# A change to a kernel

A Trainium2 kernel in raw Bass. Each change is traced through the code before it is run; then its result is given, and at the end why.

## The inputs

From the reference program:

~~~python
kernel_name = 'mk_vit_tower_postln_d1_tok_img768_r4_0dd60a'
~~~

The reference program's inputs, by name, type and shape:

~~~text
x: float32 [64, 224, 224, 3]
L0_tok_W: float32 [768, 192]
L0_tok_b: float32 [192]
L0_tok_class_token: float32 [192]
L0_tok_pos_emb: float32 [197, 192]
L0_attn_w_attn: float32 [192, 576]
L0_attn_b_attn: float32 [576]
L0_attn_w_proj: float32 [192, 192]
L0_attn_b_proj: float32 [192]
L0_ffn_Wg: float32 [192, 8]
L0_ffn_W1: float32 [8, 192, 1024]
L0_ffn_W2: float32 [8, 512, 192]
~~~

## The kernel

This version passes the check below. Parts that the changes do not touch are left out, as marked.

~~~python
from contextlib import ExitStack
import concourse.bass as bass
from concourse import mybir
F32 = mybir.dt.float32
F32R = mybir.dt.float32r
F16 = mybir.dt.float16
BF16 = mybir.dt.bfloat16
I32 = mybir.dt.int32
U32 = mybir.dt.uint32
ALU = mybir.AluOpType
ACT = mybir.ActivationFunctionType
AX = mybir.AxisListType
P = 128
B, T, C = 64, 197, 192
N = B * T
NH, HD = 12, 16
KT = 768 // P
C2 = C - P
NPAIR = B // 2
TI = T + 1
TP = 2 * TI
T1 = TI - P
STEPS = NH
NSTEP = NPAIR * STEPS
E, K2 = 8, 2
# ... lines 26 to 29 left out
NSLOT = E * K2 * SEG
# ... lines 31 to 34 left out
VW = HD + 1
HM = HID // P
WCOLS = 2 * 2 * HID + HM * C
NWORDS = 256
TRIES = 3
# ... lines 40 to 53 stand in the diff
    names = [n for _, _, n, _ in PIECES]
    upto = names.index(before) if before else len(names)
    return sum(1 for _, st, _, b in PIECES[:upto] if b == bank and st in stages)
def uses_before(i, bank):
    if isinstance(i, int):
        return sum(uses(bank, stages_of(n)) for n in range(i))
# ... lines 60 to 64 left out
        for par in range(2):
# ... lines 66 to 68 left out
def wait(eng, sem, value):
    if not (isinstance(value, int) and value <= 0):
        eng.wait_ge(sem, value)
class Words:
    def __init__(self, eng, words):
        self.eng, self.words, self.n = eng, words, 0
    def wait(self, *waits):
        for sem, value in waits:
            wait(self.eng, sem, value)
        self.n += 1
        w = self.words
        self.eng.tensor_tensor(w[:, self.n:self.n + 1], w[:, 0:1], w[:, 0:1], ALU.add)
def is_step(n):
    return not isinstance(n, int) or 0 <= n < NSTEP
class Banks:
    def __init__(self, i, stages, full, drained):
        self.i, self.stages, self.full, self.drained = i, stages, full, drained
        self.bank = {name: b for _, _, name, b in PIECES}
# ... lines 87 to 91 left out
    def wait_free(self, eng, name):
        wait(eng, self.drained[self.bank[name]], self.count(name))
    def wait_full(self, eng, name):
        wait(eng, self.full[self.bank[name]], self.count(name) + 1)
    def is_drained(self, name):
        return self.drained[self.bank[name]], self.count(name) + 1
    def wait_drained(self, eng, name):
        wait(eng, *self.is_drained(name))
class Chain:
    def __init__(self, eng, sem, base):
        self.eng, self.sem, self.base, self.n = eng, sem, base, 0
# ... lines 103 to 105 left out
    def sync(self):
        wait(self.eng, *self.last())
    def last(self):
        return self.sem, self.base + self.n
def repeat(ap, n):
    s = list(ap.shape)
    return ap.unsqueeze(1).broadcast_to([s[0], n] + s[1:])
def attention_block(nc, d):
    with ExitStack() as ctx:
        def sb(name, shape, dt):
            return ctx.enter_context(nc.sbuf_tensor(name, shape, dt))
        def sem(name):
            return ctx.enter_context(nc.semaphore(name))
        wtok_hi, wtok_lo = (sb(n, [P, KT, 2 * P], F32R) for n in ("wtok_hi", "wtok_lo"))
# ... lines 120 to 125 left out
        addend = sb("addend", [P, 2, TI], F32)
# ... lines 127 to 129 left out
        ident = sb("ident", [P, P], F32)
# ... lines 131 to 136 left out
        zeros = sb("zeros", [P, C], F32)
        word_v, word_p = sb("word_v", [1, NWORDS], F32), sb("word_p", [1, NWORDS], F32)
        x = [sb(f"x{n}", [P, KT, TP], F32) for n in range(2)]
        x_hi, x_lo = (sb(n, [P, KT, TP], F32R) for n in ("x_hi", "x_lo"))
        ht = [sb(f"ht{n}", [P, TP], F32) for n in range(2)]
        h0_hi, h0_lo, h1 = (sb(n, [P, TP], F32R) for n in ("h0_hi", "h0_lo", "h1"))
# ... lines 143 to 152 left out
        rmax = [sb(f"rmax{n}", [P, 2, 2], F32) for n in range(2)]
        maxrow = [sb(f"maxrow{n}", [2, TI], F32R) for n in range(2)]
        p32 = [sb(f"p32_{n}", [P, 2, TI + T1], F32) for n in range(2)]
        p_hi = [sb(f"p_hi{n}", [P, 2, TI + T1], F16) for n in range(2)]
        p_lo = [sb(f"p_lo{n}", [P, 2, TI + T1], F16) for n in range(2)]
# ... lines 158 to 165 left out
        xt0, xt1 = sb("xt0", [P, TP], F32), sb("xt1", [C2, TP], F32)
        logit, top = sb("logit", [P, 4, E], F32), sb("top", [P, 4, E], F32)
        topi = sb("topi", [P, 4, E], U32)
        idf, rank, over, sl = (sb(n, [P, 4, K2], F32) for n in ("idf", "rank", "over", "sl"))
        slot = [sb(f"slot{n}", [P, 4, K2], I32) for n in range(2)]
        oh = sb("oh", [P, 4, K2, E], F32)
        ohb, acc = sb("ohb", [P, 4, K2 * E], BF16), sb("acc", [P, 5, K2 * E], BF16)
        pos, po = sb("pos", [P, 4, K2 * E], F32), sb("po", [P, 4, K2 * E], F32)
        carry = sb("carry", [P, K2 * E], F32)
# ... lines 175 to 181 stand in the diff
        s_whi, s_set = sem("weights_hi"), sem("buffers_set")
        s_blank, s_clear = sem("blank_ready"), sem("dram_cleared")
        full = [sem("general0_full"), sem("general1_full")]
        drained = [sem("general0_drained"), sem("general1_drained")]
# ... lines 186 to 191 stand in the diff
        s_d2, s_d3 = sem("vector_step2"), sem("vector_step3")
        s_s, s_m = sem("scores_full"), sem("max_ready")
        s_mt, s_mrow = sem("max_turned"), sem("max_row_ready")
        s_st, s_exp = sem("turned_scores_full"), sem("exp_ready")
        s_mask, s_phi, s_plo = sem("p_masked"), sem("p_hi_ready"), sem("p_lo_ready")
        s_pv, s_pvt, s_y = sem("pv_full"), sem("pv_taken"), sem("y_ready")
# ... lines 198 to 203 left out
        loads = [(wg0, "wg0"), (wg1, "wg1"), (bqk, "bqk"),
                 (bvp, "bvp"), (postab, "pos"), (biastab, "bias"), (selb, "sel"),
                 (row2b, "row2"), (ident, "ident"), (masks, "masks"), (iota8, "iota8"),
                 (kbase, "kbase"), (valid, "valid"), (tid, "tid")]
# ... lines 208 to 214 stand in the diff
            part = [vs[par][:, :, :, c, 0:HD] for c in range(3)]
            return (part, vh[par][:, :, 0:C].rearrange("p t (h e) -> p t h e", e=HD),
                    vrest[:].rearrange("p t (h e) -> p t h e", e=HD))
        block = ctx.enter_context(nc.Block())
        @block.sync
        def _(sp):
            sp.dma_start(wtok, d["wtok"]).then_inc(s_w, 16)
            sp.dma_start(raw, d["raw"]).then_inc(s_w, 16)
            for dst, name in loads:
# ... lines 224 to 233 stand in the diff
                    for n, (im, hf, _, _) in enumerate(TILES):
                        sp.dma_start(d["x1"][bass.ds(p * (2 * T) + (im * T + hf * P), REAL[n]), :],
                                     pay[par][0:REAL[n], n, 2:2 + C]).then_inc(s_st1[par], 16)
# ... lines 237 to 242 stand in the diff
                             (acc, 0.0), (carry, 0.0), (zeros, 0.0), (p32[0], 0.0), (p32[1], 0.0),
                             (pay[0], 0.0), (pay[1], 0.0), (vs[0], 0.0), (vs[1], 0.0), (blank, 0.0),
                             (word_v, 0.0), (word_p, 0.0)):
                pool.memset(t[:], value).then_inc(s_set, 1)
# ... lines 247 to 252 left out
            def x_rest(p, q, k):
                pool.wait_ge(s_xhi, p * KT + (k + 1))
                pool.tensor_tensor(x_lo[:, k], x[q][:, k], x_hi[:, k].bitcast(F32), ALU.subtract)\
                    .then_inc(s_xlo, 1)
# ... lines 257 to 260 left out
            def body(i, turn, par, stages):
                for s in range(STEPS):
                    n = (i - 1) * STEPS + s - 2
                    if (2 in stages or s < 2) and is_step(n):
                        b = s % 2
                        words.wait((s_exp, n + 1))
# ... lines 267 to 275 left out
                    if s < 8 and 4 in stages:
                        p, o = i - 3, 1 - par
                        t, k = s // 2, s % 2
                        if s == 0:
                            words.wait((s_clear, 16 * NCLEAR), (s_slot, p + 1))
                        first = 2 if k == 0 else 0
                        pool.indirect_dma_start(
                            d["lists"][:, :],
                            bass.IndirectOffsetOnAxis(ap=slot[o][0:REAL[t], t, k:k + 1], axis=0),
                            pay[o][0:REAL[t], t, first:first + ROW], None,
                            bounds_check=NSLOT - 1, oob_is_err=False).then_inc(s_sc[o], 16)
# ... lines 287 to 293 stand in the diff
                    if s in XSTEPS and 1 in stages:
                        x_rest(i + 1, 1 - par, s - XSTEPS[0])
                if 1 in stages:
                    part, v3, r3 = v_parts(par)
                    pool.wait_ge(s_vhi, i * 2 + 1)
                    pool.tensor_tensor(r3, v3, part[0], ALU.subtract).then_inc(s_vstep, 1)
                    pool.wait_ge(s_vhi, i * 2 + 2)
                    pool.tensor_tensor(part[2], r3, part[1], ALU.subtract).then_inc(s_vsplit, 1)
            run_bodies(pool, body)
            for par in range(2):
                pool.wait_ge(s_sc[par], NPAIR // 2 * 8 * 16)
        @block.scalar
        def _(act):
            act.wait_ge(s_blank, 2)
            act.wait_ge(s_set, SETS)
            for e in range(E):
                for k in range(K2):
                    at = (e * K2 + k) * SEG
                    dst = d["lists"][at:at + SEG, :].rearrange("(p a t) c -> p a (t c)", p=P, t=TRIES)
                    src = blank[:, k].rearrange("p t c -> p (t c)")
                    act.dma_start(dst, repeat(src, SEG // P // TRIES)).then_inc(s_clear, 16)
# ... lines 315 to 318 left out
            act.activation(sel[:].rearrange("p a b -> p (a b)"), selb[:], ACT.Copy).then_inc(s_const, 1)
# ... lines 320 to 326 left out
            act.activation(wtok_hi[:], wtok, ACT.Copy).then_inc(s_whi, 1)
            def x_round(q, k):
                act.activation(x_hi[:, k], x[q][:, k], ACT.Copy).then_inc(s_xhi, 1)
            act.wait_ge(s_x[0], 16)
            for k in range(KT):
                x_round(0, k)
            def twice(dst, src):
                return act.activation(dst[:].rearrange("p t (a b) -> p t a b", a=2),
                                      src[:, :, P:C].unsqueeze(2).broadcast_to([P, 4, 2, C2]), ACT.Copy)
            def hi_pair(g, name, dst, sem_):
                g.wait_full(act, name)
                act.activation(dst, G[g.bank[name]][:, 0:TP], ACT.Copy).then_inc(sem_, 1)
            def body(i, turn, par, stages):
                g = body_at(i)
                for s in range(STEPS):
# ... lines 342 to 348 stand in the diff
                        act.wait_ge(s_st, n - 1)
                        wait(act, s_plo, n - 3)
# ... lines 351 to 363 stand in the diff
                        elif name[:2] == "QK":
                            t = int(name[2:])
                            g.wait_full(act, name)
                            act.activation(qk_hi[t][:], src[:, 0:TP], ACT.Identity,
                                           bias=bqk[:, t:t + 1]).then_inc(s_hi1, 1)
                        elif name[:2] == "SL" and int(name[2:]) % 2 == 0:
# ... lines 370 to 372 left out
                            act.activation(dst[par][:, 2 * (q // 4) + q % 2, :], src[:, 0:TP], ACT.Copy)\
                                .then_inc(drained[g.bank[name]], 1)
                        elif name == "TR0":
                            g.wait_full(act, name)
                            act.activation(xt0[:], src[:, 0:TP], ACT.Copy)\
                                .then_inc(drained[g.bank[name]], 1)
                        elif name == "TR1":
                            g.wait_full(act, name)
                            act.activation(xt1[:], src[0:C2, 0:TP], ACT.Copy)\
                                .then_inc(drained[g.bank[name]], 1)
                        elif name == "RT":
                            act.wait_ge(s_dif, i - 1)
                            act.activation(ex[:], dif[:], ACT.Exp).then_inc(s_ex, 1)
                    if s == 3 and 3 in stages:
                        act.wait_ge(s_y, (i - 1) * 2)
                        twice(y_twice, y32[par]).then_inc(s_ytwice, 1)
                    if (2 in stages or s < 2) and is_step(n - 2):
                        act.wait_ge(s_mask, n * 2 - 2)
                        wait(act, s_pv, n - 3)
                        act.activation(p_hi[s % 2][:], p32[s % 2][:], ACT.Copy).then_inc(s_phi, 1)
# ... lines 393 to 399 stand in the diff
                    part, v3, r3 = v_parts(par)
                    g.wait_drained(act, "V2")
                    g.wait_drained(act, "V3")
                    act.activation(part[0], v3, ACT.Copy).then_inc(s_vhi, 1)
                    act.wait_ge(s_vstep, i + 1)
                    act.activation(part[1], r3, ACT.Copy).then_inc(s_vhi, 1)
# ... lines 406 to 408 left out
        def _(pe):
# ... lines 410 to 412 left out
            def turned(g, name, src, first, width=P):
                g.wait_free(pe, name)
                b = g.bank[name]
                for t, (_, _, col, rows) in enumerate(TILES):
                    mm = pe.transpose(G[b][0:width, col:col + rows],
                                      src[0:rows, t, first:first + width], ident[0:rows, 0:rows])
                mm.then_inc(full[b], 1)
            def five(out, lhs, rhs):
# ... lines 421 to 426 stand in the diff
                for s in range(STEPS):
                    n = (i - 1) * STEPS + s
                    im, j = s // 6, s % 6
                    c0 = im * TI
                    if 2 in stages:
                        if s == 0:
                            body_at(i - 1).wait_drained(pe, "SL10")
                            body_at(i - 1).wait_drained(pe, "SL11")
                        wait(pe, s_m, n)
                        for hh in range(2):
                            hp = slice(64 * hh, 64 * hh + 64)
# ... lines 438 to 440 left out
                            pe.matmul(S[0:T1, hh, P:P + TI], qs[pb][hp, j, c0 + P:c0 + TI],
                                      ks[pb][hp, j, c0:c0 + TI], start=True, stop=False)
                            mm = pe.matmul(S[0:T1, hh, 2 * P:2 * P + T1], identb[0:T1, 0:T1],
                                           maskb[0:T1, 0:T1], start=False, stop=True)
                        mm.then_inc(s_s, 1)
                    if (2 in stages or s < 1) and is_step(n - 1):
# ... lines 447 to 454 stand in the diff
                        im2, j2 = s2 // 6, s2 % 6
                        cc, b2 = im2 * TI, (pb if s >= 2 else par)
                        row = maxrow[s % 2]
                        pe.wait_ge(s_mrow, n - 1)
                        wait(pe, s_exp, n - 2)
                        for hh in range(2):
                            hp = slice(64 * hh, 64 * hh + 64)
                            pe.matmul(ST[:, hh, 0:TI], ks[b2][hp, j2, cc:cc + P],
                                      qs[b2][hp, j2, cc:cc + TI], start=True, stop=False)
                            pe.matmul(ST[:, hh, 0:TI], row2[:, hh, :], row[:], start=False, stop=True)
                            pe.matmul(ST[0:T1, hh, TI:TI + T1], ks[b2][hp, j2, cc + P:cc + TI],
                                      qs[b2][hp, j2, cc + P:cc + TI], start=True, stop=False)
                            mm = pe.matmul(ST[0:T1, hh, TI:TI + T1], row2[:, hh, 0:T1],
                                           row[:, P:TI], start=False, stop=True)
# ... lines 469 to 487 stand in the diff
                            else:
                                pe.wait_ge(s_ytwice, i - 1)
                                turned(g, name, y_twice, 0)
                        elif name[:2] == "TR":
                            if name == "TR0":
                                pe.wait_ge(s_x1, i - 1)
                                turned(g, name, pay[par], 2)
                            else:
                                turned(g, name, pay[par], 2 + P, C2 + 2)
                        elif name[:2] == "QK":
                            t = int(name[2])
                            if t == 0:
                                pe.wait_ge(s_hlo, (i + 1) * 2)
                            g.wait_free(pe, name)
                            w = slice(t * P, (t + 1) * P)
                            five(G[b][:, 0:TP],
                                 [wa_hi[:, 0, w], wa_hi[:, 0, w], wa_lo[:, 0, w], wa_hi[:, 1, w],
                                  wa_lo[:, 1, w]],
                                 [h0_hi[:], h0_lo[:], h0_hi[:], h1[:], h1[:]]).then_inc(full[b], 1)
                        elif name[:2] == "SL":
# ... lines 508 to 511 left out
                            for part in range(2):
                                mm = pe.matmul(G[b][:, 0:TP], sel[:, 4 * which + 2 * jj + part, :],
                                               (qk_lo if part else qk_hi)[t][:],
                                               start=(part == 0), stop=(part == 1))
                            mm.then_inc(full[b], 1)
                        elif name[0] == "V":
# ... lines 518 to 526 left out
                            pe.matmul(out, h1[:, c], wa_hi[:, 1, w], start=False, stop=True)\
                                .then_inc(full[b], 1)
                        elif name[:2] == "PR":
                            if name == "PR0":
                                g.wait_drained(pe, "TY0")
                                g.wait_drained(pe, "TY1")
                            g.wait_free(pe, name)
                            for hf in range(2):
                                _, _, col, rows = TILES[2 * int(name[2]) + hf]
                                c = slice(col, col + rows)
                                mm = five(G[b][0:rows, hf * C:(hf + 1) * C],
# ... lines 538 to 540 left out
                            mm.then_inc(full[b], 1)
                        elif name == "LG":
                            g.wait_drained(pe, "TR0")
                            g.wait_drained(pe, "TR1")
                            g.wait_free(pe, name)
                            for t, (_, _, col, rows) in enumerate(TILES):
                                o = G[b][0:rows, t * E:(t + 1) * E]
                                pe.matmul(o, xt0[:, col:col + rows], wg0[:], start=True, stop=False)
                                mm = pe.matmul(o, xt1[:, col:col + rows], wg1[:], start=False, stop=True)
                            mm.then_inc(full[b], 1)
                        elif name == "RT":
                            pe.wait_ge(s_dif, i - 1)
                            g.wait_free(pe, name)
                            w = 4 * K2 * E
                            pe.matmul(G[b][:, 0:w], onesb, acc[:, 0:4].rearrange("p a b -> p (a b)"),
                                      start=True, stop=False)
                            pe.matmul(G[b][:, 0:w], lowb, ohb[:].rearrange("p a b -> p (a b)"),
# ... lines 558 to 563 stand in the diff
                        b3, q = (pb if s >= 3 else par), (s - 3) % 2
                        pe.wait_ge(s_plo, n - 2)
                        wait(pe, s_pvt, n - 3)
                        if s3 == 0:
                            pe.wait_ge(s_vsplit, i - (0 if s >= 3 else 1))
                        for hh in range(2):
                            hd = 2 * j3 + hh
                            v0 = vs[b3][:, 2 * im3, hd].rearrange("p a b -> p (a b)")
                            v1 = vs[b3][0:T1, 2 * im3 + 1, hd].rearrange("p a b -> p (a b)")
                            o0 = PV[:, hh * 3 * VW:(hh + 1) * 3 * VW]
                            o1 = PV[0:T1, P + hh * 3 * VW:P + (hh + 1) * 3 * VW]
                            pe.matmul(o0, p_hi[q][:, hh, 0:P], v0, start=True, stop=False)
                            pe.matmul(o0, p_lo[q][:, hh, 0:P], v0, start=False, stop=True)
                            pe.matmul(o1, p_hi[q][:, hh, P:TI], v0, start=True, stop=False)
                            pe.matmul(o1, p_lo[q][:, hh, P:TI], v0, start=False, stop=False)
                            pe.matmul(o1, p_hi[q][0:T1, hh, TI:TI + T1], v1, start=False, stop=False)
                            mm = pe.matmul(o1, p_lo[q][0:T1, hh, TI:TI + T1], v1, start=False, stop=True)
                        mm.then_inc(s_pv, 1)
            run_bodies(pe, body)
        @block.vector
        def _(dve):
            dve.wait_ge(s_w, 16 * (len(loads) + 2))
            dve.tensor_tensor(addend[:], postab[:], biastab[:], ALU.add).then_inc(s_const, 1)
# ... lines 587 to 589 left out
            dve.tensor_tensor(wa_lo[:].rearrange("p a b -> p (a b)"), raw[:, 0:a],
                              wa_hi[:].rearrange("p a b -> p (a b)").bitcast(F32), ALU.subtract)
            dve.tensor_tensor(wp_lo[:].rearrange("p a b -> p (a b)"), raw[:, a:],
                              wp_hi[:].rearrange("p a b -> p (a b)").bitcast(F32), ALU.subtract)\
                .then_inc(s_wsplit, 1)
            dve.wait_ge(s_vhset, 1)
            dve.wait_ge(s_set, SETS)
            dve.wait_ge(s_const, READY)
            words = Words(dve, word_v)
# ... lines 599 to 604 stand in the diff
                p = i - 2
                ch = Chain(dve, s_d3, p * D3)
                pb = pay[par]
                for s in range(STEPS):
                    n = (i - 1) * STEPS + s
                    if 2 in stages:
                        dve.wait_ge(s_s, n + 1)
                        wait(dve, s_mt, n - 1)
                        q = s % 2
                        dve.tensor_reduce(rmax[q][:, 0, :], S[:, :, 0:P], AX.X, ALU.max, negate=True)
                        dve.tensor_reduce(rmax[q][0:T1, 1, :], S[0:T1, :, P:P + TI], AX.X, ALU.max,
                                          negate=True).then_inc(s_m, 1)
# ... lines 617 to 632 stand in the diff
                            rest(src, hi, lo, every if k == 0 else upper).then_inc(drained[b], 1)
                        elif name[:2] == "QK":
                            t = int(name[2])
                            dve.wait_ge(s_hi1, i * 5 + (t + 3))
                            dve.scalar_tensor_tensor(
                                out=qk_lo[t][:], in0=src[:, 0:TP], scalar=bqk[:, t:t + 1],
                                in1=qk_hi[t][:].bitcast(F32), op0=ALU.add, op1=ALU.subtract)\
                                .then_inc(drained[b], 1)
                        elif name[:2] == "SL" and int(name[2:]) % 2 == 1:
# ... lines 642 to 644 left out
                            dve.tensor_copy(dst[par][:, 2 * (q // 4) + q % 2, :], src[:, 0:TP])\
                                .then_inc(drained[b], 1)
                        elif name[0] == "V":
                            g.wait_full(dve, name)
                            wait(dve, s_vsplit, i - 1)
                            t = int(name[1])
                            rows = TILES[t][3]
                            dve.tensor_tensor(vh[par][0:rows, t, :], src[0:rows, 0:2 * C],
                                              bvp[0:rows, :], ALU.add).then_inc(drained[b], 1)
                        elif name[:2] == "PR":
# ... lines 655 to 661 left out
                            ins.then_inc(drained[b], 1)
                            if name == "PR1":
                                g.wait_drained(dve, "PR0")
                                g.wait_drained(dve, "PR1")
# ... lines 666 to 668 left out
                                words.wait(ch.last())
# ... lines 670 to 675 left out
                        elif name == "LG":
# ... lines 677 to 680 left out
                            dve.tensor_copy(dst[0:T1, :, 1], lv[0:T1, :, 1]).then_inc(drained[b], 1)
                            words.wait(g.is_drained("LG"))
# ... lines 683 to 685 left out
                            words.wait(ch.last())
# ... lines 687 to 705 left out
                        elif name == "RT":
# ... lines 707 to 712 left out
                            dve.tensor_tensor(carry[:], src[:, w:w + K2 * E], carry[:], ALU.add)\
                                .then_inc(drained[b], 1)
# ... lines 715 to 726 left out
                            ch.mark(dve.tensor_tensor(slot[par][:], sl[:], over[:], ALU.add))
                            dve.wait_ge(s_ex, p + 1)
                            ch.mark(dve.tensor_scalar(den[:], ex[:], 1.0, None, ALU.add))
                            ch.sync()
                            ch.mark(dve.reciprocal(pb[:, :, C + 2], den[:]))
                            ch.mark(dve.tensor_copy(pb[:, :, C + 3], tid[:]))
                            ch.mark(dve.tensor_scalar(pb[:, :, 1], tid[:], float(N), None, ALU.add))
                            ch.sync()
                            ch.mark(dve.tensor_scalar(tid[:], tid[:], float(2 * T), None, ALU.add))
# ... lines 736 to 745 stand in the diff
                            dve.wait_ge(s_sc[par], (turn - 1) * 8 * 16)
                        dve.wait_ge(s_rstd, p + 1)
                        for t in range(4):
                            ins = dve.tensor_scalar(pb[:, t, 2:2 + C], r[:, t, :], mv[:, t, 0:1],
                                                    rstd[:, t:t + 1], ALU.subtract, ALU.mult)
                        ins.then_inc(s_x1, 1)
                    if (2 in stages or s < 2) and is_step(n - 2):
                        q = s % 2
                        dve.wait_ge(s_phi, n - 1)
                        dve.tensor_tensor(p_lo[q][:], p32[q][:], p_hi[q][:], ALU.subtract)\
                            .then_inc(s_plo, 1)
                    if (2 in stages or s < 3) and is_step(n - 3):
                        s3 = (s - 3) % STEPS
                        im3, j3 = s3 // 6, s3 % 6
                        dve.wait_ge(s_pv, n - 2)
                        if j3 == 0:
                            wait(dve, s_y, (i - 1 if s >= 3 else i - 2) * 2 + im3)
                        for hf, rows in ((0, P), (1, T1)):
                            v = PV[0:rows, hf * P:hf * P + 6 * VW]\
                                .rearrange("p (h c d) -> p h d c", h=2, c=3)
                            ins = dve.tensor_reduce(ys[0:rows, hf, 2 * j3:2 * j3 + 2, :], v, AX.X, ALU.add)
                        ins.then_inc(s_pvt, 1)
                        if j3 == 5:
                            y = y32[1 - par if s >= 3 else par]
                            dve.wait_ge(s_pvt, n - 2)
                            done = (i - 1 if s >= 3 else i - 2) * 2 + (im3 + 1)
                            dve.reciprocal(rden[:], ys[:, :, :, HD]).then_inc(s_d2, 1)
                            dve.wait_ge(s_d2, done)
                            for hf in range(2):
                                ins = dve.tensor_tensor(
                                    y[:, 2 * im3 + hf, :].rearrange("p (h e) -> p h e", e=HD),
# ... lines 777 to 782 stand in the diff
    NC2 = 2 * CPE
    W1C = 2 * 2 * HID
    with ExitStack() as ctx:
        def sb(name, shape, dt):
            return ctx.enter_context(nc.sbuf_tensor(name, shape, dt))
        def sem(name):
            return ctx.enter_context(nc.semaphore(name))
        ident = sb("e_ident", [P, P], F32)
# ... lines 791 to 797 left out
        wt = [sb(f"wt{n}", [P, 3], F32) for n in range(4)]
# ... lines 799 to 808 left out
        XT = [ctx.enter_context(nc.psum_tensor(f"XT{n}", [P, 512], F32)) for n in range(2)]
# ... lines 810 to 830 left out
        def parts(j, e):
            cols, to = weight_piece(j)
            src = raw[e][:, cols]
# ... lines 834 to 838 left out
        def _(sp):
            sp.dma_start(ident[:], d["ident"]).then_inc(s_id, 16)
            for e in range(2):
                sp.dma_start(raw[e][:], d["wexp"][e]).then_inc(s_raw[e], 16)
            chunk_rows = d["lists"].rearrange("(n p t) c -> n p t c", p=P, t=3)
            with sp.Fori(0, E // 2) as it:
                for cc in range(NC2):
                    if cc < 2:
                        sp.wait_ge(s_split, it * NC2 + cc if cc else it * NC2)
                    else:
                        sp.wait_ge(s_split, it * NC2 + (cc - 1))
                    sp.dma_start(rows[cc % 2][:], chunk_rows[it * NC2 + cc])\
                        .then_inc(s_rows[cc % 2], 16)
                    if cc % CPE == 2:
                        e = cc // CPE
                        sp.wait_ge(s_wlo, it * 20 + 10 * (e + 1))
                        sp.dma_start(raw[e][:], d["wexp"][it * 2 + (e + 2)]).then_inc(s_raw[e], 16)
        @block.gpsimd
        def _(pool):
# ... lines 858 to 861 left out
            for j in range(10):
                src, hi, _ = parts(j, 0)
                pool.tensor_copy(hi, src).then_inc(s_whi, 1)
            def scatter(it, cc, t):
                n = 3 * cc + t
                words.wait((s_yout, it * (3 * NC2) + (n + 1)))
# ... lines 868 to 872 left out
            def columns_twice(it, cc):
                q, (x0, _, _) = cc % 2, layout(cc)
                words.wait((s_rows[q], it * (NC2 // 2 * 16) + 16 * (cc // 2 + 1)),
# ... lines 876 to 879 left out
            with pool.Fori(0, E // 2) as it:
                columns_twice(it, 0)
                for cc in range(NC2):
# ... lines 883 to 887 left out
                    words.wait((s_ug, it * (4 * NC2) + 4 * cc))
                    src, hi, _ = parts(j, e)
                    pool.tensor_copy(hi, src).then_inc(s_whi, 1)
# ... lines 891 to 895 left out
            for q in range(6):
                pool.wait_ge(s_out[q], 16 * (E // 2) * (NC2 // 2))
        @block.tensor
        def _(pe):
            pe.wait_ge(s_id, 16)
            def turn_rows(it, cc):
# ... lines 902 to 906 left out
                for t in range(3):
                    mm = pe.transpose(XT[1][:, t * P:(t + 1) * P], twice[cc % 2][:, t, :], ident[:])
                mm.then_inc(s_xt, 1)
            def first(it, cc, m):
# ... lines 911 to 919 left out
                for bank, c in ((GT[m % 2], HID + m * P), (UP[m % 2], m * P)):
                    w = slice(c, c + P)
                    for k, (a, b) in enumerate(((w1_hi[e][:, 0, w], x0_hi[q]), (w1_hi[e][:, 0, w], x0_lo[q]),
                                                (w1_lo[e][:, 0, w], x0_hi[q]), (w1_hi[e][:, 1, w], x1[q]),
                                                (w1_lo[e][:, 1, w], x1[q]))):
                        mm = pe.matmul(bank[:, 0:TILE3], a, b[:], start=(k == 0), stop=(k == 4))
                mm.then_inc(s_ug, 1)
            def second(it, cc, t):
# ... lines 928 to 936 left out
                for m in range(HM):
# ... lines 938 to 944 left out
                    if m == HM - 1:
                        mm = wide()
                mm.then_inc(s_y, 1)
# ... lines 948 to 959 left out
        def _(act):
            def rows_hi(it, cc):
                act.wait_ge(s_xt, it * NC2 + (cc + 1))
                act.activation(x0_hi[cc % 2][:], XT[0][:, 0:TILE3], ACT.Copy).then_inc(s_xhi, 1)
                act.activation(x1[cc % 2][:], XT[1][:, 0:TILE3], ACT.Copy).then_inc(s_xhi, 1)
            def y_lo(it, cc, t):
                n = 3 * cc + t
                act.wait_ge(s_y, it * (3 * NC2) + (n + 1))
                act.activation(ylo[n % 2][:], Y[n % 2][:, C:2 * C], ACT.Copy,
                               scale=wt[cc % 4][:, t:t + 1]).then_inc(s_ylo, 1)
            def hidden_hi(it, cc, m):
                act.wait_ge(s_a, it * (4 * NC2) + (4 * cc + m + 1))
                act.activation(a_hi[cc % 2][:, m], a32[m % 2][:], ACT.Copy).then_inc(s_ahi, 1)
# ... lines 973 to 988 left out
        def _(dve):
            def split_piece(k, j, e):
                dve.wait_ge(s_whi, k)
                src, hi, lo = parts(j, e)
                dve.tensor_tensor(lo, src, hi.bitcast(F32), ALU.subtract).then_inc(s_wlo, 1)
            for j in range(10):
                split_piece(j + 1, j, 0)
            def rows_lo(it, cc):
# ... lines 997 to 1008 left out
                dve.tensor_tensor(x1[q][C2:P, :], XT[1][C2:P, 0:TILE3], x1[q][C2:P, :].bitcast(F32),
                                  ALU.subtract).then_inc(s_split, 1)
            def y_out(it, cc, t):
# ... lines 1012 to 1015 left out
                dve.scalar_tensor_tensor(out=yout[q][:], in0=Y[n % 2][:, 0:C], scalar=wt[cc % 4][:, t:t + 1],
                                         in1=ylo[n % 2][:], op0=ALU.mult, op1=ALU.add).then_inc(s_yout, 1)
            def hidden_lo(it, cc, m):
                dve.wait_ge(s_ahi, it * (4 * NC2) + (4 * cc + m + 1))
                dve.tensor_tensor(a_lo[cc % 2][:, m], a32[m % 2][:], a_hi[cc % 2][:, m].bitcast(F32),
                                  ALU.subtract).then_inc(s_alo, 1)
# ... lines 1022 to 1039 left out
def last_block(nc, d, out):
# ... lines 1041 to 1044 left out
    RT = 5
    RP = REST // RT
    assert RP * RT == REST and RP <= P
    with ExitStack() as ctx:
        def sb(name, shape, dt):
            return ctx.enter_context(nc.sbuf_tensor(name, shape, dt))
        def sem(name):
            return ctx.enter_context(nc.semaphore(name))
# ... lines 1053 to 1080 left out
        def _(sp):
            def body(c, turn, q, rows, t):
                wait(sp, s_o, c - (NB - 1))
                for dst, v, ap, f in ((a, x_v, d["x1"], 0), (y0, y0_v, d["y"], 0), (y1, y1_v, d["y"], N)):
                    src = v[c] if rows == P else rest(ap, f)
                    sp.dma_start(dst[q][0:rows, 0:t, :], src).then_inc(s_in[q], 16)
            chunks(sp, body)
        @block.gpsimd
        def _(pool):
# ... lines 1090 to 1092 left out
            def power(c, q, rows, t):
                pool.wait_ge(s_var, c + 1)
                wait(pool, s_o, c - (NB - 1))
                pool.tensor_tensor(rstd[q][0:rows, 0:t], var[q][0:rows, 0:t], half[0:rows, 0:t],
                                   ALU.pow).then_inc(s_rstd, 1)
            def body(c, turn, q, rows, t):
                pool.wait_ge(s_in[q], (turn + 1) * 48)
                pool.tensor_tensor(a[q][0:rows, 0:t], a[q][0:rows, 0:t], y0[q][0:rows, 0:t],
                                   ALU.add).then_inc(s_sum, 1)
# ... lines 1102 to 1106 left out
        def _(dve):
# ... lines 1108 to 1114 left out
            def body(c, turn, q, rows, t):
                dve.wait_ge(s_sum, c + 1)
                dve.tensor_tensor(a[q][0:rows, 0:t], a[q][0:rows, 0:t], y1[q][0:rows, 0:t],
                                  ALU.add).then_inc(s_all, 1)
# ... lines 1119 to 1124 left out
                words.wait((s_stat, c + 1), (s_o, c - (NB - 1)))
# ... lines 1126 to 1134 left out
        def _(act):
            def body(c, turn, q, rows, t):
                wait(act, s_st[q], turn * 16)
# ... lines 1138 to 1156 left out
def kernel(x, L0_tok_W, L0_tok_b, L0_tok_class_token, L0_tok_pos_emb, L0_attn_w_attn,
           L0_attn_b_attn, L0_attn_w_proj, L0_attn_b_proj, L0_ffn_Wg, L0_ffn_W1, L0_ffn_W2):
    import ml_dtypes
    import numpy as np
    import concourse.bacc as bacc
    from concourse.bass_utils import run_bass_kernel_spmd
    f32, bf16 = np.float32, ml_dtypes.bfloat16
# ... lines 1164 to 1172 stand in the diff
        return np.stack([w[:P], np.concatenate([w[P:], w[P:]])], axis=1)
    heads = np.arange(C).reshape(3, 64)
    order = np.concatenate([np.concatenate([g, C + g]) for g in heads] + [2 * C + np.arange(C)])
    wa, ba = np.asarray(L0_attn_w_attn)[:, order], np.asarray(L0_attn_b_attn)[order]
    wp, bp = np.asarray(L0_attn_w_proj), np.asarray(L0_attn_b_proj)
    wa = np.concatenate([wa, np.eye(C, dtype=f32)], axis=1)
    ins["raw"] = np.concatenate([feature_tiles(wa).reshape(P, -1), feature_tiles(wp).reshape(P, -1)], axis=1)
    ins["bqk"] = ba[:2 * C].reshape(3, P).T
    ins["bvp"] = np.broadcast_to(np.concatenate([ba[2 * C:], bp]), (P, 2 * C))
    def image_columns(t):
        full = np.zeros((C, TI), f32)
# ... lines 1184 to 1196 left out
    for jj in range(2):
        for hh in range(2):
            for r in range(4):
                for e in range(HD):
                    src, dst = HD * (2 * jj + hh) + e, 64 * hh + HD * r + e
# ... lines 1202 to 1225 left out
~~~

## The check

Each version is built for the chip and then run in the instruction-level simulator with its race detector on. The run must end, and the outputs must be finite and agree with the reference within bounds. A version can fail by a data race, a semaphore race, a deadlock, NaN or inf, wrong values, a read of memory that it has not written, or a refusal by the build. The simulator fills memory that was never written with NaN and refuses most reads of bytes that still belong to an earlier tile. The race detector takes semaphore waits and drains, with what follows from them, as order. Queue order serves between TensorE's matmuls and transposes, except in the row-tile case below; on another engine it does not order a compute instruction's write after an earlier compute instruction's read, whatever the distance. It also counts as data races, when nothing orders them, two engines on one PSUM bank and 32-partition quadrant, reads included; two matmuls from different row tiles of one tiling mode into one bank and quadrant; and two Pool instructions in which different Q7 cores both read or both write the same 16 partitions, the cores being counted from each operand's start partition. A wait on an engine's compute instruction covers its earlier compute instructions. Most reads of SBUF or PSUM bytes last written under another tensor's name are refused, padding included.

## Change 1, to the kernel above

~~~diff
--- before.py
+++ after.py
@@ -40,14 +40,14 @@
 TILES = [(im, hf, im * TI + hf * P, T1 if hf else P) for im in range(2) for hf in range(2)]
 REAL = [T - P if hf else P for _, hf, _, _ in TILES]
 PIECES = [
-    (0, 1, "E0", 0), (1, 1, "E1", 1),
-    (3, 1, "QK0", 0), (3, 1, "QK1", 1), (4, 3, "TY0", 0), (4, 3, "TY1", 1),
-    (4, 1, "QK2", 0), (5, 3, "PR0", 1), (5, 1, "SL0", 0), (5, 1, "SL1", 1), (6, 3, "PR1", 0),
-    (6, 1, "SL2", 1), (6, 1, "SL3", 0), (7, 1, "SL4", 1), (7, 1, "SL5", 0), (7, 1, "V0", 1),
-    (8, 3, "TR0", 0), (8, 3, "TR1", 1), (8, 1, "SL6", 0), (8, 1, "SL7", 1),
-    (9, 3, "LG", 0), (9, 1, "SL8", 1), (9, 1, "V1", 0), (10, 1, "SL9", 1), (10, 1, "SL10", 0),
-    (10, 1, "V2", 1), (11, 3, "RT", 0), (11, 1, "SL11", 1), (11, 1, "V3", 0),
+    (1, 1, "QK0", 0), (2, 1, "QK1", 1), (2, 1, "QK2", 0), (3, 1, "SL0", 1), (3, 1, "SL1", 0),
+    (4, 3, "TY0", 1), (4, 3, "TY1", 0), (4, 1, "SL2", 1), (4, 1, "SL3", 0), (5, 3, "PR0", 1),
+    (5, 1, "SL4", 0), (6, 3, "PR1", 1), (6, 1, "SL5", 0), (7, 1, "V0", 1), (7, 1, "SL6", 0),
+    (8, 3, "TR0", 1), (8, 3, "TR1", 0), (8, 1, "SL7", 1), (9, 3, "LG", 0), (9, 1, "SL8", 1),
+    (9, 1, "V1", 0), (10, 1, "SL9", 1), (10, 1, "SL10", 0), (10, 1, "V2", 1), (11, 3, "RT", 0),
+    (11, 1, "SL11", 1), (11, 1, "V3", 0),
 ]
+EMBED = {5: (0, 0), 6: (0, 2), 7: (0, 4), 9: (1, 0), 10: (1, 2), 11: (1, 4)}
 def stages_of(i):
     return tuple(k for k in (1, 2, 3, 4) if 0 <= i - (k - 1) < NPAIR)
 def uses(bank, stages, before=None):
@@ -175,7 +175,8 @@
         dif, ex, den = (sb(n, [P, 4], F32) for n in ("dif", "ex", "den"))
         G = [ctx.enter_context(nc.psum_tensor(f"G{n}", [P, 512], F32)) for n in range(2)]
         PV = ctx.enter_context(nc.psum_tensor("PV", [P, 512], F32))
-        MT = ctx.enter_context(nc.psum_tensor("MT", [P, 512], F32))
+        MT = PV[0:2, 2 * P:2 * P + TI]
+        EB = ctx.enter_context(nc.psum_tensor("EB", [P, 512], F32))
         S = ctx.enter_context(nc.psum_tensor("S", [P, 2, 512], F32))
         ST = ctx.enter_context(nc.psum_tensor("ST", [P, 2, 512], F32))
         s_w, s_const = sem("weights_loaded"), sem("constants_ready")
@@ -186,6 +187,7 @@
         s_x = [sem("x0_loaded"), sem("x1_loaded")]
         s_hi1, s_hi3 = sem("hi_part1"), sem("hi_part3")
         s_ytwice = sem("y_columns_twice")
+        s_ef, s_ed = sem("embedded"), sem("embedding_drained")
         s_xhi, s_xlo, s_hlo = sem("x_hi_part"), sem("x_split"), sem("h_split")
         s_vstep, s_vsplit = sem("v_rest"), sem("v_split")
         s_vhi = sem("v_rounded")
@@ -208,7 +210,7 @@
         SETS = 17
         NCLEAR = E * K2 + 1
         READY = 5
-        XSTEPS = range(4, 4 + KT)
+        XSTEPS = range(KT)
         def body_at(i):
             return Banks(i, stages_of(i) if isinstance(i, int) else (1, 2, 3, 4), full, drained)
         def v_parts(par):
@@ -224,10 +226,11 @@
                 sp.dma_start(dst[:], d[name]).then_inc(s_w, 16)
             sp.dma_start(x[0][:], d["xt"][0]).then_inc(s_x[0], 16)
             sp.wait_ge(s_wsplit, 1)
+            sp.dma_start(x[1][:], d["xt"][1]).then_inc(s_x[1], 16)
             def body(i, turn, par, stages):
                 if 1 in stages:
-                    wait(sp, s_xlo, i * KT)
-                    sp.dma_start(x[1 - par][:], d["xt"][i + 1]).then_inc(s_x[1 - par], 16)
+                    sp.wait_ge(s_xlo, (i + 1) * KT)
+                    sp.dma_start(x[par][:], d["xt"][i + 2]).then_inc(s_x[par], 16)
                 if 3 in stages:
                     p = i - 2
                     sp.wait_ge(s_x1, p + 1)
@@ -237,6 +240,7 @@
             run_bodies(sp, body)
             for par in range(2):
                 sp.wait_ge(s_st1[par], NPAIR // 2 * 4 * 16)
+                sp.wait_ge(s_x[par], (NPAIR // 2 + 1) * 16)
         @block.gpsimd
         def _(pool):
             for t, value in ((vh[0], 0.0), (logit, 0.0), (r, 0.0), (ys, 1.0), (half, -0.5),
@@ -287,7 +291,7 @@
                     if s == 7 and 3 in stages:
                         pool.wait_ge(s_var, i - 1)
                         pool.tensor_tensor(rstd[:], rstd[:], half[:], ALU.pow).then_inc(s_rstd, 1)
-                    if s == 1 and 1 in stages:
+                    if s == 0 and 1 in stages:
                         pool.wait_ge(s_hi1, i * 5 + 1)
                         pool.tensor_tensor(h0_lo[:], ht[0][:], h0_hi[:].bitcast(F32), ALU.subtract)\
                             .then_inc(s_hlo, 1)
@@ -342,7 +346,7 @@
                     n = (i - 1) * STEPS + s
                     if (2 in stages or s < 1) and is_step(n - 1):
                         act.wait_ge(s_mt, n)
-                        act.activation(maxrow[(s - 1) % 2][:], MT[0:2, 0:TI], ACT.Copy)\
+                        act.activation(maxrow[(s - 1) % 2][:], MT[:, 0:TI], ACT.Copy)\
                             .then_inc(s_mrow, 1)
                     if (2 in stages or s < 2) and is_step(n - 2):
                         b = s % 2
@@ -351,13 +355,13 @@
                         act.activation(p32[b][:, :, 0:TI], ST[:, :, 0:TI], ACT.Exp, scale=SCALE)
                         act.activation(p32[b][0:T1, :, TI:TI + T1], ST[0:T1, :, TI:TI + T1],
                                        ACT.Exp, scale=SCALE).then_inc(s_exp, 1)
+                    if s == 0 and 1 in stages:
+                        for k in range(2):
+                            act.wait_ge(s_ed, i * 2 + (k + 1))
+                            act.activation((h0_hi, h1)[k][:], ht[k][:], ACT.Copy).then_inc(s_hi1, 1)
                     for name in g.pieces(s):
                         src = G[g.bank[name]]
-                        if name[0] == "E":
-                            g.wait_drained(act, name)
-                            k = int(name[1])
-                            act.activation((h0_hi, h1)[k][:], ht[k][:], ACT.Copy).then_inc(s_hi1, 1)
-                        elif name == "TY0":
+                        if name == "TY0":
                             hi_pair(g, name, y0_hi[:], s_hi3)
                         elif name == "TY1":
                             hi_pair(g, name, y1[:], s_hi3)
@@ -393,7 +397,7 @@
                     if s in XSTEPS and 1 in stages:
                         k = s - XSTEPS[0]
                         if k == 0:
-                            g.wait_full(act, "E1")
+                            act.wait_ge(s_ef, (i + 1) * 2)
                             act.wait_ge(s_x[1 - par], (turn + 1 + par) * 16)
                         x_round(1 - par, k)
                 if 1 in stages:
@@ -421,6 +425,21 @@
                 for n in range(5):
                     mm = pe.matmul(out, lhs[n], rhs[n], start=(n == 0), stop=(n == 4))
                 return mm
+            def embed(p, ft, k0):
+                if ft == 0:
+                    pe.wait_ge(s_xlo, p * KT + (k0 + 2))
+                if k0 == 0:
+                    wait(pe, s_ed, p * 2 + ft)
+                w = slice(ft * P, (ft + 1) * P)
+                for k in (k0, k0 + 1):
+                    for c, (wt, xp) in enumerate(((wtok_hi, x_hi), (wtok_lo, x_hi), (wtok_hi, x_lo))):
+                        mm = pe.matmul(EB[:, 0:TP], wt[:, k, w], xp[:, k],
+                                       start=(k == 0 and c == 0), stop=(k == KT - 1 and c == 2))
+                if k0 == KT - 2:
+                    mm.then_inc(s_ef, 1)
+            for ft in range(2):
+                for k0 in range(0, KT, 2):
+                    embed(0, ft, k0)
             def body(i, turn, par, stages):
                 g = body_at(i)
                 pb = 1 - par
@@ -447,8 +466,8 @@
                         q = (s - 1) % 2
                         pe.wait_ge(s_m, n)
                         wait(pe, s_mrow, n - 1)
-                        pe.transpose(MT[0:2, 0:P], rmax[q][:, 0, :], ident[:])
-                        pe.transpose(MT[0:2, P:TI], rmax[q][0:T1, 1, :], ident[0:T1, 0:T1])\
+                        pe.transpose(MT[:, 0:P], rmax[q][:, 0, :], ident[:])
+                        pe.transpose(MT[:, P:TI], rmax[q][0:T1, 1, :], ident[0:T1, 0:T1])\
                             .then_inc(s_mt, 1)
                     if (2 in stages or s < 2) and is_step(n - 2):
                         s2 = (s - 2) % STEPS
@@ -469,19 +488,7 @@
                         mm.then_inc(s_st, 1)
                     for name in g.pieces(s):
                         b = g.bank[name]
-                        if name[0] == "E":
-                            if name == "E0":
-                                pe.wait_ge(s_xlo, (i + 1) * KT)
-                            g.wait_free(pe, name)
-                            w = slice(int(name[1]) * P, (int(name[1]) + 1) * P)
-                            for k in range(KT):
-                                for c, (wt, xp) in enumerate(((wtok_hi, x_hi), (wtok_lo, x_hi),
-                                                              (wtok_hi, x_lo))):
-                                    mm = pe.matmul(G[b][:, 0:TP], wt[:, k, w], xp[:, k],
-                                                   start=(k == 0 and c == 0),
-                                                   stop=(k == KT - 1 and c == 2))
-                            mm.then_inc(full[b], 1)
-                        elif name[:2] == "TY":
+                        if name[:2] == "TY":
                             if name == "TY0":
                                 pe.wait_ge(s_y, (i - 1) * 2)
                                 turned(g, name, y32[par], 0)
@@ -558,6 +565,8 @@
                                       start=False, stop=True)
                             pe.matmul(G[b][:, w:w + K2 * E], onesb, acc[:, 4], start=True, stop=True)\
                                 .then_inc(full[b], 1)
+                    if 1 in stages and s in EMBED:
+                        embed(i + 1, *EMBED[s])
                     if (2 in stages or s < 3) and is_step(n - 3):
                         s3 = (s - 3) % STEPS
                         im3, j3 = s3 // 6, s3 % 6
@@ -599,6 +608,16 @@
             D3 = 23
             def rest(src, hi, lo, rows):
                 return dve.tensor_tensor(lo[rows], src[rows, 0:TP], hi[rows].bitcast(F32), ALU.subtract)
+            def embedded(p, k):
+                dve.wait_ge(s_ef, p * 2 + (k + 1))
+                wait(dve, s_hlo, p * 2)
+                dve.scalar_tensor_tensor(
+                    out=ht[k][:].rearrange("p (a b) -> p a b", a=2),
+                    in0=EB[:, 0:TP].rearrange("p (a b) -> p a b", a=2),
+                    scalar=1.0 / 255.0, in1=repeat(addend[:, k], 2),
+                    op0=ALU.mult, op1=ALU.add).then_inc(s_ed, 1)
+            embedded(0, 0)
+            embedded(0, 1)
             def body(i, turn, par, stages):
                 g = body_at(i)
                 every, upper = slice(0, P), slice(C2, P)
@@ -617,16 +636,7 @@
                     for name in g.pieces(s):
                         b = g.bank[name]
                         src = G[b]
-                        if name[0] == "E":
-                            g.wait_full(dve, name)
-                            k = int(name[1])
-                            wait(dve, s_hlo, i * 2)
-                            dve.scalar_tensor_tensor(
-                                out=ht[k][:].rearrange("p (a b) -> p a b", a=2),
-                                in0=src[:, 0:TP].rearrange("p (a b) -> p a b", a=2),
-                                scalar=1.0 / 255.0, in1=repeat(addend[:, k], 2),
-                                op0=ALU.mult, op1=ALU.add).then_inc(drained[b], 1)
-                        elif name[:2] == "TY":
+                        if name[:2] == "TY":
                             k = int(name[2])
                             dve.wait_ge(s_hi3, p * 2 + (k + 1))
                             hi, lo = (y0_hi, y0_lo) if k == 0 else (y1, y1)
@@ -736,10 +746,12 @@
                             dve.tensor_tensor(pb[:, :, 0], ex[:], pb[:, :, C + 2], ALU.mult)\
                                 .then_inc(s_slot, 1)
                             assert ch.n == D3, ch.n
-                    if s == 2 and 1 in stages:
+                    if s == 0 and 1 in stages:
                         dve.wait_ge(s_hi1, i * 5 + 2)
                         dve.tensor_tensor(h1[C2:P], ht[1][C2:P], h1[C2:P].bitcast(F32), ALU.subtract)\
                             .then_inc(s_hlo, 1)
+                    if s == 8 and 1 in stages:
+                        embedded(i + 1, 0)
                     if s == 7 and 3 in stages:
                         if not isinstance(i, int) or p >= 2:
                             dve.wait_ge(s_st1[par], (turn - 1) * 4 * 16)
@@ -777,6 +789,8 @@
                                     ys[:, hf, :, 0:HD],
                                     rden[:, hf].unsqueeze(2).broadcast_to([P, NH, HD]), ALU.mult)
                             ins.then_inc(s_y, 1)
+                if 1 in stages:
+                    embedded(i + 1, 1)
             run_bodies(dve, body)
 def expert_block(nc, d):
     CPE = K2 * SEG // TILE3
@@ -1164,9 +1178,9 @@
     ins = {}
     px = np.asarray(x).reshape(B, 14, 16, 14, 16, 3).transpose(2, 4, 5, 0, 1, 3)
     px = px.reshape(KT, P, NPAIR, 2, T - 1)
-    xt = np.zeros((NPAIR + 1, P, KT, 2, TI), f32)
+    xt = np.zeros((NPAIR + 2, P, KT, 2, TI), f32)
     xt[:NPAIR, ..., 1:T] = px.transpose(2, 1, 0, 3, 4)
-    ins["xt"] = xt.reshape(NPAIR + 1, P, KT, TP)
+    ins["xt"] = xt.reshape(NPAIR + 2, P, KT, TP)
     twice = np.concatenate([np.arange(C), np.arange(P, C)])
     ins["wtok"] = np.asarray(L0_tok_W)[:, twice].reshape(KT, P, 2 * P).transpose(1, 0, 2)
     def feature_tiles(w):
~~~

### Trace

1. The hunks in order.
- PIECES loses E0 and E1 and reassigns steps and banks on G[0]/G[1]. EMBED is new.
- `MT = PV[0:2, 2 * P:2 * P + TI]` replaces a PSUM tensor of its own. EB is a new bank.
- s_ef and s_ed are new semaphores. XSTEPS moves to steps 0..5.
- sync: x[1] is loaded early, the body loads xt[i+2] into x[par], and there is one more final wait.
- Pool: the h0_lo split moves from s==1 to s==0.
- ACT: maxrow reads the new MT, the h0_hi/h1 rounding moves to s==0, and x_round waits s_ef.
- PE: `embed` writes EB. The transposes write the new MT. The E piece is removed.
- DVE: `embedded` reads EB. The h1 split moves to s==0.
- Host: xt has NPAIR+2 entries.

2. PSUM space. G takes 2 banks, PV 1, EB 1, S 2 (`[P, 2, 512]` F32 is 4 KiB a partition) and ST 2. That is 8 banks of 2 KiB, exactly the memory. MT now has its bytes inside PV's bank.

3. Column overlap inside PV. VW = 17, so o0 covers columns 0..101 and o1 covers 128..229. MT covers 256..453 of rows 0..1. No bytes are shared, and all are below 512. The bank is shared, however, and rows 0..1 lie in quadrant 0, which o0 and o1 also occupy. The Trainium skill's PSUM page says that two engines on one bank and quadrant collide even at disjoint columns, reads included. So three pairs must now be ordered: PE transposes into MT against DVE reads of PV, ACT reads of MT against PE matmuls into PV, and ACT reads of MT against DVE reads of PV.

4. Does anything order DVE's read of PV before PE's next transposes? Take body 1 with n = s.
At PE step 3: PV(0) is written under `pe.wait_ge(s_plo, n - 2)` (1) and `wait(pe, s_pvt, n - 3)` (0). Then `mm.then_inc(s_pv, 1)` gives s_pv = 1.
At DVE step 3: the step begins with the S reductions and `.then_inc(s_m, 1)`, so s_m = 4. Only after the pieces and p_lo does it reach `dve.wait_ge(s_pv, n - 2)` (1), then two tensor_reduce reads of PV, then s_pvt = 1.
At PE step 4: S(4) waits `wait(pe, s_m, n)`, 4, which was posted before DVE read PV. The transposes of step 3 wait `pe.wait_ge(s_m, n)`, 4, and `wait(pe, s_mrow, n - 1)`, 3. The s_pvt wait of this step (1) comes later, in front of PV(1).
s_mrow = 3 is posted by ACT after it reads MT(2), early in ACT step 3. Of the attention steps' counts, ACT's preceding instructions wait on s_mt, s_st and s_mask from earlier steps; none of ACT's earlier waits needs DVE's read of PV(0).

5. Could a wait on a piece close it? The pieces of PE step 3 come before PV(0) in the queue, so they cannot wait on a read of PV(0). Between PV(0) and the transposes of step 4, PE issues only S(4), with the s_m wait above; its SL10/SL11 waits occur only at s == 0. Lines 438 to 440 stand inside the S loop and are left out; the printed transposing block goes straight from its two waits to `pe.transpose(MT[:, 0:P], ...)`. So PE can write quadrant 0 of PV's bank while DVE reads `PV[0:rows, ...]` in the same quadrant. The pair is unordered on printed lines.

6. A middle trip, n = 100: PE step 100 transposes after s_m >= 100 and s_mrow >= 99. DVE's read of PV(96) sits at the end of DVE step 99, after s_m = 100 was posted. The same gap appears at every step.

7. ACT's read of MT against PE's matmuls into PV. At n = 3, ACT waits `act.wait_ge(s_mt, n)` (3) and reads MT(2) into maxrow. PE in step 3 goes on from those transposes to ST(1), which needs s_mrow >= 2, then to PV(0), which needs s_plo >= 1. p_lo(0) is made in DVE step 2 after s_phi >= 1, which ACT posts in step 2, before its read of MT(2). Nothing makes PV(0) wait for s_mrow = 3. The same holds at n = 12, where step 0 has no pieces at all: PV(9) needs s_plo >= 10 and s_pvt >= 9, neither of which covers ACT's read of MT(11). This is a second unordered pair on the bank.

8. ACT's read against DVE's read: ACT reads MT(n-1) in its step n on s_mt = n, while DVE in step n-1 may still read PV(n-4). Neither engine waits on the other there. This is a third pair of the same kind.

9. Accumulation bits: the transposes come between complete PV groups on PE's own queue, and each PV group's first matmul has start=True. Values are not harmed by the bits.

10. EB. embed(p,0) starts after `wait(pe, s_ed, p * 2 + ft)`, 2p. embed(p,1) starts after s_ed >= 2p+1. DVE reads after s_ef >= 2p+1 and 2p+2. For p = 1: PE writes at s = 5..7, s_ef = 3, DVE drains at s = 8, s_ed = 3, PE resumes at s = 9, and DVE drains at the body's end. It is ordered and has no cycle. ht is overwritten only after `wait(dve, s_hlo, p * 2)`, and that count follows both splits, which follow ACT's reads.

11. x buffers. x_hi is rewritten from s = 0 after s_ef >= (i+1)*2, when embed(i) is finished. sync's s_xlo >= (i+1)*KT covers the last Pool read of x[par] for pair i, and ACT's read before it. ACT's `(turn + 1 + par) * 16`: at i = 0 x[1] needs 16, the early load; at i = 1 x[0] needs 32, the initial load plus body 0's. At the end each buffer has 1 + 16 loads, matching `NPAIR // 2 + 1`. Index i+2 reaches 33 and xt has 34 entries.

12. s_hi1 stays at 5 per pair: h0, h1, then three QK. The waits i*5+1, +2 and t+3 agree. QK0 at s = 1 waits s_hlo = 2(i+1), which Pool and DVE post at s = 0. No deadlock appears.

13. Weighing: embedding, x loads and counters hold. Placing MT in PV's bank leaves PE, ACT and DVE meeting on one bank and quadrant without waits, at every step from n = 3. The counters that guard MT (s_m, s_mrow) and those that guard PV (s_pvt, s_plo) were not joined. The forecast is a data race in the form of a PSUM bank conflict, expected before any value could go wrong.

Verdict before the run: it fails with a data race (chance of passing: 5 in 100).

### Result

The version failed with a data race.

~~~text
PsumBankConflict: PSUM bank conflict (core 0): PE WRITE(PV) and the earlier Activation READ(PV) both use PSUM bank 2, partitions 0-31, and nothing orders them: the earlier instruction is Activation instruction #61 and engine PE is only synchronized with Activation instructions through #59.
Prior Instruction I-1013 : ACT Activation wait:S[max_turned]>=3 out=[dt.float32r@maxrow0_set:[[198, 2], [1, 198]]] in=[dt.float32@PV_set+256:[[512, 2], [1, 198]], 0, 1, 0] func=ActivationFunctionType.Copy  update:S[max_row_ready]++1
Current Instruction I-2406 :  PE Matmult wait:S[v_split]>=1 out=[dt.float32@PV_set:[[512, 128], [1, 51]]] in=[dt.bfloat16@vs0_set:[[2448, 128], [1, 51]], dt.float16@p_hi0_set:[[536, 128], [1, 128]]] start_tensor_calc=True stop_tensor_calc=False tile_size=(128, 128) tile_position=(0, 0) 
~~~

## Trying a fix

Step 7 found this pair: I-1013 is ACT's read of MT(2), whose wait on max_turned reaches 3; I-2406 is PV(0) in bank 2, partitions 0-31. MT needs a bank without DVE: ST's spare columns 268 to 465, with ST written before the transposes.

~~~diff
--- before.py
+++ after.py
@@ -176,8 +176,8 @@
         G = [ctx.enter_context(nc.psum_tensor(f"G{n}", [P, 512], F32)) for n in range(2)]
         PV = ctx.enter_context(nc.psum_tensor("PV", [P, 512], F32))
-        MT = PV[0:2, 2 * P:2 * P + TI]
         EB = ctx.enter_context(nc.psum_tensor("EB", [P, 512], F32))
         S = ctx.enter_context(nc.psum_tensor("S", [P, 2, 512], F32))
         ST = ctx.enter_context(nc.psum_tensor("ST", [P, 2, 512], F32))
+        MT = ST[0:2, 0, TI + T1:2 * TI + T1]
         s_w, s_const = sem("weights_loaded"), sem("constants_ready")
         s_whi, s_set = sem("weights_hi"), sem("buffers_set")
@@ -463,11 +463,4 @@
                                            maskb[0:T1, 0:T1], start=False, stop=True)
                         mm.then_inc(s_s, 1)
-                    if (2 in stages or s < 1) and is_step(n - 1):
-                        q = (s - 1) % 2
-                        pe.wait_ge(s_m, n)
-                        wait(pe, s_mrow, n - 1)
-                        pe.transpose(MT[:, 0:P], rmax[q][:, 0, :], ident[:])
-                        pe.transpose(MT[:, P:TI], rmax[q][0:T1, 1, :], ident[0:T1, 0:T1])\
-                            .then_inc(s_mt, 1)
                     if (2 in stages or s < 2) and is_step(n - 2):
                         s2 = (s - 2) % STEPS
@@ -487,4 +480,11 @@
                                            row[:, P:TI], start=False, stop=True)
                         mm.then_inc(s_st, 1)
+                    if (2 in stages or s < 1) and is_step(n - 1):
+                        q = (s - 1) % 2
+                        pe.wait_ge(s_m, n)
+                        wait(pe, s_mrow, n - 1)
+                        pe.transpose(MT[:, 0:P], rmax[q][:, 0, :], ident[:])
+                        pe.transpose(MT[:, P:TI], rmax[q][0:T1, 1, :], ident[0:T1, 0:T1])\
+                            .then_inc(s_mt, 1)
                     for name in g.pieces(s):
                         b = g.bank[name]
~~~

In step n, ST(n-2) waits for s_mrow n-1 and s_exp n-2, so ACT's earlier reads of the bank are over before PE writes it. ACT waits for s_mt n before its exp, so the transposes are over too. ST's groups are complete before the transposes clear the bits, and eight banks still suffice. No new cycle appears; the remaining risk is a fault of the moved pieces that the first one hid. Chance of passing: 85 in 100.

The patched version passed the check.

The run confirms that no race is left in the simulator; the patched version was not run on a chip. The patch cures the fault: MT leaves PV's bank for one that only PE and ACT use, and the swap lets waits already present order them. EB keeps its bank. Given up is the chance for a step's transposes to overlap ACT's exp of ST(n-3). MT's move and the swap were not tested separately.

## Why change 1 failed

The deciding rule is the check's bank-and-quadrant rule, which the Trainium skill's PSUM page supports: TensorE writing while ScalarE reads one bank and quadrant raises PSUM_COLLISION, disjoint columns included, and reads come back wrong. Before the change MT was a PSUM tensor of its own, so its accesses and those of PV were in different banks and needed no order. A chip would be harmed whenever the two overlap in time (not run).

The trace in hindsight. Step 7 decided it: it named the reported pair and trip, with s_mrow = 3 missing and only 2 waited for. The result settles that pair.

The pairs of steps 4 and 8 were not reported by this run. The patched version has neither, because DVE does not touch the bank that now holds MT.

Step 5 said which lines were left out. Step 7 did not say that any waits of SL0 and SL1 in PE step 3 stand in left-out lines. Step 13's spread, "at every step from n = 3", rests on such lines for the ACT and PE pair. If SL2 and SL7 wait for a free bank, as their left-out lines likely do, they wait for TY0 and TR0, which ACT takes after its read of MT in the same step; steps 4 and 8 of a body would then be ordered for that pair wherever stages 1 and 3 are both live (inferred).

To carry over. When a PSUM tile moves into another tensor's bank, list every engine that touches either tile in a shared quadrant and find the waits, direct or through other engines, that order each cross-engine pair, because disjoint columns do not separate them.
